# A change to a kernel

A Trainium2 kernel in raw Bass. Each change is traced through the code before it is run; then its result is given, and at the end why.

## The inputs

From the reference program:

~~~python
kernel_name = 'mk_decoder_preln_d1_seqx_r4_e0f460'
~~~

The reference program's inputs, by name, type and shape:

~~~text
x: float32 [16, 256, 512]
ctx_2048: float32 [16, 256, 512]
L0_attn_q_w: float32 [512, 512]
L0_attn_q_b: float32 [512]
L0_attn_k_w: float32 [512, 512]
L0_attn_k_b: float32 [512]
L0_attn_v_w: float32 [512, 512]
L0_attn_v_b: float32 [512]
L0_attn_o_w: float32 [512, 512]
L0_attn_o_b: float32 [512]
L0_xattn_ssm_kernel: float32 [32, 512]
L0_xattn_D: float32 [32]
L0_ffn_w_gate_up: float32 [2816, 512]
L0_ffn_w_down: float32 [512, 1408]
~~~

## The kernel

This version passes the check below. Parts that the changes do not touch are left out, as marked.

~~~python
from contextlib import ExitStack
import concourse.bass as bass
from concourse import mybir
F32 = mybir.dt.float32
F32R = mybir.dt.float32r
F16 = mybir.dt.float16
BF16 = mybir.dt.bfloat16
ALU = mybir.AluOpType
ACT = mybir.ActivationFunctionType
AX_X = mybir.AxisListType.X
P = 128
B, S, D = 16, 256, 512
TT, DT = S // P, D // P
H, HD = 16, 32
HPT = P // HD
# ... lines 16 to 18 left out
VW = HD + 1
VP = HD + 2
NH, HJ = 32, 8
LT = D // P
HB = 8
PAIRS = HJ * (HJ + 1) // 2
WRAP = HJ + HJ // 2
I_FF = 1408
CH = [(0, 512), (512, 512), (1024, 384)]
IT = I_FF // P
QMAX, EPS_Q = 127.0, 1e-8
MAGIC = 1.5 * 2.0 ** 23
def reached(eng, sem, value):
    if not isinstance(value, int) or value > 0:
        eng.wait_ge(sem, value)
def alone(eng, sem):
    eng.wait_ge(sem, 1)
# ... lines 36 to 59 left out
    x1d = nc.dram_tensor("x_after_attention", (B, S, D), F32, kind="Internal").ap()
    with ExitStack() as top:
        eye_f = top.enter_context(nc.sbuf_tensor("eye_f", [P, P], F32))
        eye_b = top.enter_context(nc.sbuf_tensor("eye_b", [P, P], BF16))
# ... lines 64 to 67 left out
def attention(nc, ctx, x, wqT, wkT, wvT, woT, bq, bk, bv, bo, eye, mask, x1d, eye_f, eye_b):
    sb = lambda n, s, d: ctx.enter_context(nc.sbuf_tensor(n, s, d))
    ps = lambda n, s, d: ctx.enter_context(nc.psum_tensor(n, s, d))
    sem = lambda n: ctx.enter_context(nc.semaphore(n))
# ... lines 72 to 170 left out
    with nc.Block() as block:
# ... lines 172 to 255 left out
        def _(pe):
# ... lines 257 to 266 left out
            def job(i, p, n, k, jobs, step, bank, x_done):
# ... lines 268 to 275 left out
                if name == "A":
                    pe.wait_ge(attb_done, (i + off + 1) * HPT)
                    for t in range(DT):
                        mm = nc.tensor.transpose(bank[:, t * P:(t + 1) * P], att[1 - p][:, m, t * P:(t + 1) * P], eye_f[:])
                    mm.then_inc(g_full, 1)
                if name == "QK":
# ... lines 282 to 285 left out
                    for w, side in both:
                        mm = split3(bank[:, side * S:(side + 1) * S],
# ... lines 288 to 291 left out
                if name == "V":
                    q = (p + off) % 2
                    mm = split3(bank[:], lambda t: (xT_hi[q][:, t, m * P:(m + 1) * P], xT_lo[q][:, t, m * P:(m + 1) * P]),
# ... lines 295 to 297 left out
                if name == "O":
# ... lines 299 to 301 left out
                    mm = split3(bank[:], lambda t: (aT_hi[:, m, t, :], aT_lo[:, m, t, :]),
# ... lines 303 to 305 left out
            def scores(hn, h, p):
                reached(pe, exp_done, hn - 1)
                bank, (t, j) = s_ps[h % 2], divmod(h, HPT)
                for q0, w, at in ((0, P, 0), (P, S, P)):
                    nc.tensor.matmul(bank[:, at:at + w], q_st[p][:, j, t, q0:q0 + P], k_st[p][:, j, t, 0:w],
                                     start=True, stop=False)
                    mm = nc.tensor.matmul(bank[:, at + w - P:at + w], eye_b[:], mask_b[:], start=False, stop=True)
                mm.then_inc(s_full, 1)
            def turn(hn, h):
                pe.wait_ge(exp_done, hn + 1)
                reached(pe, plo_done, hn - 1)
                for c in range(3):
                    mm = nc.tensor.transpose(t_ps[h % 2][:, c * P:(c + 1) * P], prob[h % 2][:, c * P:(c + 1) * P], eye_f[:])
                mm.then_inc(t_full, 1)
            def values(hn, h, gn, p):
# ... lines 321 to 324 left out
                for q, tiles in ((0, ((0, 0),)), (1, ((0, 1), (1, 2)))):
                    dst = bank[:, (q * HPT + h % HPT) * VW:(q * HPT + h % HPT + 1) * VW]
                    for kt, c in tiles:
# ... lines 328 to 331 left out
                        mm = nc.tensor.matmul(dst, pl, v_hi[p][:, kt, h, 0:VW], start=False, stop=last)
# ... lines 333 to 369 left out
        def _(act):
# ... lines 371 to 388 left out
            def exps(hn, h):
                act.wait_ge(max_done, hn + 1)
                reached(act, t_full, hn - 1)
                for t, (at, w) in enumerate(((0, P), (P, S))):
                    ins = nc.scalar.activation(prob[h % 2][:, at:at + w], s_ps[h % 2][:, at:at + w], ACT.Exp,
                                               bias=negmax[:, h % 2, t:t + 1])
# ... lines 395 to 425 left out
        def _(dve):
            def low(i, p, n, job, bank, h):
                name, m, off, _, _ = job
                q = (p + off) % 2
                if name == "O":
# ... lines 431 to 433 left out
                    nc.vector.tensor_tensor(x_out[:, m, :], bank[:], x_res[:, m, :], ALU.add).then_inc(g_free, 1)
# ... lines 435 to 451 left out
            def row_stats(i):
                dve.wait_ge(x_loaded, 16 * (i + 1))
                for t in range(TT):
                    ins = nc.vector.bn_stats(stats[:, t, :], x_in[:, t, :])
                ins.then_inc(raw_stats, 1)
                alone(dve, raw_stats)
                dve.wait_ge(raw_stats, i + 1)
                for t in range(TT):
                    ins = nc.vector.bn_aggr(mv[:, t, :], stats[:, t, :])
                ins.then_inc(stats_done, 1)
            def normalise(i, after):
                dve.wait_ge(rstd_done, i + 1)
                reached(dve, g_full, after)
                for t in range(TT):
                    nc.vector.tensor_scalar(x_n[:, t, :], x_in[:, t, :], mv[:, t, 0:1], rstd[:, t:t + 1],
                                            ALU.subtract, ALU.mult).then_inc(xn_done, 1)
# ... lines 468 to 473 left out
            def prob_low(hn, h):
                dve.wait_ge(phi_done, hn + 1)
                nc.vector.tensor_tensor(pT_lo[h % 2][:], t_ps[h % 2][:, 0:PCOL], pT_hi[h % 2][:],
                                        ALU.subtract).then_inc(plo_done, 1)
            def divide(gn, g, p):
                dve.wait_ge(pv_done, (gn + 1) * HPT)
                o = o_ps[:, 0:TT * HPT * VW].rearrange("p (t h c) -> p t h c", t=TT, h=HPT)
                nc.vector.reciprocal(rsum[:, g % 2], o[:, :, :, HD]).then_inc(rsum_done, 1)
# ... lines 482 to 526 left out
            for k, j in enumerate(JOBS_END):
                low(B, 0, n0 + k, j, g_ps[(n0 + k) % G], h0 + his(JOBS_END, k))
def mixer(nc, ctx, x1d, ctxr, kerpad, dvec, w1, w2, anti, out, eye_f, eye_b):
    sb = lambda n, s, d: ctx.enter_context(nc.sbuf_tensor(n, s, d))
    ps = lambda n, s, d: ctx.enter_context(nc.psum_tensor(n, s, d))
    sem = lambda n: ctx.enter_context(nc.semaphore(n))
    OT1, OT2 = w1.shape[0] // P, w2.shape[0] // P
    w1T = sb("w1T", [P, DT, 2 * I_FF], BF16)
    w2T = sb("w2T", [P, IT, D], BF16)
    s1_b = sb("s1_b", [P, 2 * I_FF], F32)
    s2_b = sb("s2_b", [P, D], F32)
# ... lines 538 to 549 stand in the diff
    x_q = sb("x_q", [P, D], F32)
    qT = [sb(f"qT{p}", [P, LT, 2, WRAP * HB], F32) for p in range(2)]
    prod = [sb(f"prod{p}", [P, 2, HJ * HJ * HB], F32) for p in range(2)]
    tree4 = sb("tree4", [P, 2, 4 * HJ * HB], F32)
    tree2 = sb("tree2", [P, 2, 2 * HJ * HB], F32)
# ... lines 555 to 566 stand in the diff
    up = sb("up", [P, I_FF], F32)
    hid = sb("hid", [P, I_FF], F32)
# ... lines 569 to 585 stand in the diff
    y_full, prod_done = sem("y_full"), sem("prod_done")
# ... lines 587 to 596 stand in the diff
        for r in range(4):
            body(r, r % 2)
# ... lines 599 to 605 stand in the diff
        @block.sync
# ... lines 607 to 618 stand in the diff
                sp.dma_start(toep[p][:], kerpad[bass.ds(h, 1)].rearrange("h p f -> p (h f)")).then_inc(toep_loaded[p], 16)
            def load_res(h):
                alone(sp, started)
                reached(sp, x2_done, h)
                for half in range(2):
                    sp.dma_start(x_r[half * 64:half * 64 + 64, :], tokens(x1d, h, half)).then_inc(res_in, 16)
# ... lines 625 to 643 stand in the diff
        def _(pe):
            def conv(h, p, lt):
                if lt == 0:
                    pe.wait_ge(kv_done, h + 1)
                    pe.wait_ge(toep_done, h + 1)
                reached(pe, prod_done, h * LT + lt - 1)
                for half in range(2):
                    for mt in range(lt + 1):
                        mm = nc.tensor.matmul(y_ps[lt % 2][:, half, 0:PAIRS * HB], toep[p][:, (lt - mt) * P:(lt - mt + 1) * P],
                                              kv[p][:, 2 * mt + half, :], start=mt == 0, stop=mt == lt)
                mm.then_inc(y_full, 1)
            def queries(h):
                pe.wait_ge(xq_done, h + 1)
                reached(pe, x2_done, h - 1)
                for t in range(LT):
                    mm = nc.tensor.transpose(a_ps[:, t * P:(t + 1) * P], x_q[:, t * P:(t + 1) * P], eye_f[:])
                mm.then_inc(qt_full, 1)
            def mixed(h, p):
                pe.wait_ge(yT_done, (h + 1) * LT)
                reached(pe, down_done, h - 1)
                pe.wait_ge(qt_done, h + 2 if not (isinstance(h, int) and h == NH - 1) else NH)
                for t in range(LT):
# ... lines 666 to 740 stand in the diff
                q = a_ps[:].rearrange("p (t a c) -> p t a c", t=LT, a=2)
                for a in range(2):
                    nc.scalar.copy(qT[p][:, :, a, 0:64], q[:, :, a])
                    ins = nc.scalar.copy(qT[p][:, :, a, 64:96], q[:, :, a, 0:32])
                ins.then_inc(qt_done, 1)
            def tokens_out(h):
# ... lines 747 to 768 stand in the diff
            def inv_std(done, h, mv, var, var_done, rstd, rstd_done):
                pool.wait_ge(done, h + 1)
                nc.gpsimd.tensor_tensor(var[:], mv[:, 1:2], eps2[:], ALU.add).then_inc(var_done, 1)
                pool.wait_ge(var_done, h + 1)
                nc.gpsimd.tensor_tensor(rstd[:], var[:], half_neg2[:], ALU.pow).then_inc(rstd_done, 1)
            def tree(h, p, lt):
                n, w = h * LT + lt + 1, HJ * HB
                pool.wait_ge(prod_done, n)
                pr = prod[lt % 2]
                nc.gpsimd.tensor_tensor(tree4[:], pr[:, :, 0:4 * w], pr[:, :, 4 * w:8 * w], ALU.add).then_inc(t4_done, 1)
                pool.wait_ge(t4_done, n)
                nc.gpsimd.tensor_tensor(tree2[:], tree4[:, :, 0:2 * w], tree4[:, :, 2 * w:4 * w], ALU.add).then_inc(t2_done, 1)
                pool.wait_ge(t2_done, n)
                if lt == 0:
                    reached(pool, yt_full, h - 1)
                nc.gpsimd.tensor_tensor(yT[p][:, lt, :].rearrange("p (a c) -> p a c", a=2), tree2[:, :, 0:w],
                                        tree2[:, :, w:2 * w], ALU.add).then_inc(yT_done, 1)
            def outs(h, p):
# ... lines 787 to 832 stand in the diff
                                               in1=toep[p][:, 0:P], op0=ALU.mult, op1=ALU.add).then_inc(toep_done, 1)
            def shifted(tile, n, d0, nd):
                w = HJ * HB
                ap = tile[:, :, None, 0:w].broadcast_to([P, n, nd, w])
# ... lines 837 to 846 stand in the diff
                    dve.wait_ge(qt_done, h + 1)
                reached(dve, t4_done, h * LT + lt - 1)
                w = HJ * HB
                y, q, o = y_ps[lt % 2], qT[p][:, lt], prod[lt % 2]
                y4 = y[:, :, 0:4 * w].rearrange("p a (d c) -> p a d c", d=4)
                o_slots = o[:].rearrange("p a (s b) -> p a s b", b=HB)
                nc.vector.tensor_tensor(o[:, :, 0:4 * w].rearrange("p a (d c) -> p a d c", d=4), y4,
                                        shifted(q, 2, 0, 4), ALU.mult)
                ap = o[:, :, 0:3 * w].rearrange("p a (d c) -> p a d c", d=3)
                dims = [list(a) for a in ap.ap]
                dims[2][0] = 9 * HB
                nc.vector.tensor_tensor(bass.AP(ap.tensor, ap.offset + 33 * HB, dims), y4[:, :, 1:4, :],
                                        q[:, :, None, 0:w].broadcast_to([P, 2, 3, w]), ALU.mult)
                y5 = y[:, :, 4 * w:4 * w + w // 2]
# ... lines 861 to 877 stand in the diff
                reached(dve, out_done, h - 1)
# ... lines 879 to 938 stand in the diff
        sem = lambda n: ctx.enter_context(nc.semaphore(n))
        n_all = OT1 + OT2
        raw1 = sb("raw1", [P, OT1, D], F32)
        raw2 = sb("raw2", [P, OT2, I_FF], F32)
        rows = [sb(f"rows{p}", [P, I_FF], F32) for p in range(2)]
        ints = [sb(f"ints{p}", [P, I_FF], BF16) for p in range(2)]
        ones = sb("ones", [P, P], F32)
        diag = [sb(f"diag{p}", [P, P], F32) for p in range(2)]
        wmax, scale, inv = (sb(n, [P, n_all], F32) for n in ("wmax", "scale", "inv"))
        turn_ps = [ps(f"turn_ps{p}", [P, 1024], BF16) for p in range(4)]
        sc_ps = [ps(f"sc_ps{p}", [P, 512], F32) for p in range(2)]
# ... lines 950 to 952 left out
        diag_done, spread, spread_out = sem("diag_done"), sem("spread"), sem("spread_out")
# ... lines 954 to 959 left out
        with nc.Block() as block:
            @block.sync
            def _(sp):
                for g in range(G1):
                    sp.dma_start(raw1[:, g * per:(g + 1) * per], w1[g * per * P:(g + 1) * per * P].rearrange("(t p) d -> p t d", p=P)).then_inc(loaded1, 16)
                    if g == 0:
                        sp.wait_ge(loaded1, 16)
                sp.dma_start(raw2[:], w2.rearrange("(t p) d -> p t d", p=P)).then_inc(loaded2, 16)
                sp.dma_start(anti_s[:], anti).then_inc(small, 16)
                sp.dma_start(d_b[:], dvec.broadcast_to([P, NH])).then_inc(small, 16)
                sp.wait_ge(small, 32)
# ... lines 971 to 976 stand in the diff
            def _(dve):
                groups = [(raw1[:, g * per:(g + 1) * per], g * per, per, loaded1, 16 * (g + 1)) for g in range(G1)]
                groups.append((raw2[:], OT1, OT2, loaded2, 16))
                def scales(k):
                    src, n0, n, s, v = groups[k]
                    cols = slice(n0, n0 + n)
                    dve.wait_ge(s, v)
                    nc.vector.tensor_reduce(wmax[:, cols], src, AX_X, ALU.max, apply_absolute_value=True).then_inc(max_done, 1)
                    dve.wait_ge(max_done, k + 1)
                    nc.vector.tensor_scalar(scale[:, cols], wmax[:, cols], 1.0 / QMAX, EPS_Q, ALU.mult, ALU.max).then_inc(scale_done, 1)
                    dve.wait_ge(scale_done, k + 1)
                    nc.vector.reciprocal(inv[:, cols], scale[:, cols]).then_inc(inv_done, 1)
                def take(k):
# ... lines 990 to 992 left out
                    dst = w1T[:, :, n * P:(n + 1) * P] if n < OT1 else w2T[:, b:b + nb, (n - OT1) * P:(n - OT1 + 1) * P]
                    nc.vector.tensor_copy(dst, src).then_inc(taken, 1)
                for n in range(n_all):
# ... lines 996 to 999 left out
                    nc.vector.tensor_scalar(ints[n % 2][:, 0:width(n)], rows[n % 2][:, 0:width(n)], MAGIC, None,
                                            ALU.subtract).then_inc(int_done, 1)
                    reached(dve, spread, n - 1)
                    nc.vector.tensor_scalar(diag[n % 2][:], eye_f[:], scale[:, n:n + 1], None, ALU.mult).then_inc(diag_done, 1)
                    if n > 0:
                        for k in range(first_piece[n - 1], first_piece[n]):
                            take(k)
                for k in range(first_piece[n_all - 1], len(pieces)):
                    take(k)
            @block.scalar
            def _(act):
# ... lines 1011 to 1017 stand in the diff
                    nc.scalar.activation(rows[n % 2][:, 0:width(n)], raw(n), ACT.Copy, bias=MAGIC,
                                         scale=inv[:, n:n + 1]).then_inc(row_done, 1)
                    if n > 0:
                        spread_copy(n - 1)
                spread_copy(n_all - 1)
            @block.tensor
            def _(pe):
                pe.wait_ge(ones_set, 1)
                for n in range(n_all):
                    pe.wait_ge(int_done, n + 1)
                    for k in range(first_piece[n], first_piece[n + 1]):
                        _, b, nb = pieces[k]
                        reached(pe, taken, k - 3)
                        for t in range(nb):
                            mm = nc.tensor.transpose(turn_ps[k % 4][:, t * P:(t + 1) * P], ints[n % 2][:, (b + t) * P:(b + t + 1) * P], eye_b[:])
                        mm.then_inc(turned, 1)
                    pe.wait_ge(diag_done, n + 1)
                    reached(pe, spread_out, n - 1)
                    nc.tensor.matmul(sc_ps[n % 2][:, 0:P], ones[:], diag[n % 2][:], start=True, stop=True).then_inc(spread, 1)
# ... lines 1037 to 1065 left out
~~~

## The check

Each version is built for the chip and then run in the instruction-level simulator with its race detector on. The run must end, and the outputs must be finite and agree with the reference within bounds. A version can fail by a data race, a semaphore race, a deadlock, NaN or inf, wrong values, a read of memory that it has not written, or a refusal by the build. The simulator fills memory that was never written with NaN and refuses most reads of bytes that still belong to an earlier tile.

## Change 1, to the kernel above

~~~diff
--- before.py
+++ after.py
@@ -538,12 +538,14 @@
     anti_s = sb("anti_s", [P, P], F32)
     d_b = sb("d_b", [P, NH], F32)
     half_neg2 = sb("half_neg2", [P, 1], F32)
+    minus_one = sb("minus_one", [P, 1], F32)
+    least = sb("least", [P, 1], F32)
     eps2 = sb("eps2", [P, 1], F32)
-    ffn_weights(nc, w1, w2, dvec, anti, w1T, w2T, s1_b, s2_b, anti_s, d_b, half_neg2, eps2, eye_f, eye_b, OT1, OT2)
+    ffn_weights(nc, w1, w2, dvec, anti, w1T, w2T, s1_b, s2_b, anti_s, d_b, half_neg2, minus_one, least, eps2, eye_f, eye_b, OT1, OT2)
     tokens = lambda t, h, half: t[half * HB:(half + 1) * HB, bass.ds(h * HJ, HJ), :].rearrange("b i d -> i b d")
-    x_ln = sb("x_ln", [P, D], F32)
+    x_ln = [sb(f"x_ln{p}", [P, D], F32) for p in range(2)]
     x_r = sb("x_r", [P, D], F32)
-    c_in = sb("c_in", [P, LT * 2, WRAP * HB], F32)
+    c_in = [sb(f"c_in{p}", [P, LT * 2, WRAP * HB], F32) for p in range(2)]
     toep = [sb(f"toep{p}", [P, D], F32) for p in range(2)]
     kv = [sb(f"kv{p}", [P, LT * 2, PAIRS * HB], F32) for p in range(2)]
     st2, mv2, var2, rstd2 = sb("st2", [P, 6], F32), sb("mv2", [P, 2], F32), sb("var2", [P, 1], F32), sb("rstd2", [P, 1], F32)
@@ -555,12 +557,12 @@
     yT = [sb(f"yT{p}", [P, LT, P], F32) for p in range(2)]
     x2 = [sb(f"x2_{p}", [P, D], F32) for p in range(2)]
     st3, mv3, var3, rstd3 = sb("st3", [P, 6], F32), sb("mv3", [P, 2], F32), sb("var3", [P, 1], F32), sb("rstd3", [P, 1], F32)
-    x_v = sb("x_v", [P, D], F32)
+    neg_mean = sb("neg_mean", [P, 1], F32)
+    x_c = sb("x_c", [P, D], F32)
     x_t = sb("x_t", [P, D], F32)
     x_i = sb("x_i", [P, D], BF16)
-    amax = sb("amax", [P, 1], F32)
+    amax, vmax, v_rec, x_mul = (sb(n, [P, 1], F32) for n in ("amax", "vmax", "v_rec", "x_mul"))
     sx = [sb(f"sx{p}", [P, 1], F32) for p in range(2)]
-    sx_inv = sb("sx_inv", [P, 1], F32)
     xiT = sb("xiT", [P, DT, P], BF16)
     gate = sb("gate", [P, I_FF], F32)
     silu = sb("silu", [P, I_FF], F32)
@@ -569,17 +571,18 @@
     hid_t = sb("hid_t", [P, I_FF], F32)
     hid_i = sb("hid_i", [P, I_FF], BF16)
     hiT = sb("hiT", [P, IT, P], BF16)
-    hmax, htmp = sb("hmax", [P, 1], F32), sb("htmp", [P, 1], F32)
-    sh = [sb(f"sh{p}", [P, 1], F32) for p in range(2)]
-    sh_rec, sh_inv = sb("sh_rec", [P, 1], F32), sb("sh_inv", [P, 1], F32)
+    hmax3, hmax = sb("hmax3", [P, len(CH)], F32), sb("hmax", [P, 1], F32)
+    sh, sh_rec, sh_inv = (sb(n, [P, 1], F32) for n in ("sh", "sh_rec", "sh_inv"))
     down = sb("down", [P, D], F32)
     y_out = sb("y_out", [P, D], F32)
     y_ps = [ps(f"y_ps{p}", [P, 2, 512], F32) for p in range(2)]
     f_ps = [ps(f"f_ps{p}", [P, 512], F32) for p in range(2)]
     a_ps = ps("a_ps", [P, 512], F32)
     b_ps = ps("b_ps", [P, 1024], BF16)
+    turn_ps = [f_ps[0][:].bitcast(BF16), f_ps[1][:].bitcast(BF16), b_ps[:]]
     started = sem("started")
-    ln_loaded, res_in, ctx_loaded, toep_loaded = sem("ln_loaded"), sem("res_in"), sem("ctx_loaded"), [sem(f"toep_loaded{p}") for p in range(2)]
+    ln_loaded, ctx_loaded, toep_loaded = ([sem(f"{n}{p}") for p in range(2)] for n in ("ln_loaded", "ctx_loaded", "toep_loaded"))
+    res_in = sem("res_in")
     st2_done, mv2_done, var2_done, rstd2_done, xq_done = (sem(n) for n in ("st2_done", "mv2_done", "var2_done", "rstd2_done", "xq_done"))
     kv_done, toep_done = sem("kv_done"), sem("toep_done")
     qt_full, qt_done = sem("qt_full"), sem("qt_done")
@@ -587,10 +590,12 @@
     t4_done, t2_done, yT_done = sem("t4_done"), sem("t2_done"), sem("yT_done")
     yt_full, x2_done = sem("yt_full"), sem("x2_done")
     st3_done, mv3_done, var3_done, rstd3_done = (sem(n) for n in ("st3_done", "mv3_done", "var3_done", "rstd3_done"))
-    xv_done, amax_done, sx_done, sxi_done, xt_done, xi_done = (sem(n) for n in ("xv_done", "amax_done", "sx_done", "sxi_done", "xt_done", "xi_done"))
+    nm_done, xc_done, amax_done, vmax_done, vrec_done, sx_done, xmul_done, xt_done, xi_done = (
+        sem(n) for n in ("nm_done", "xc_done", "amax_done", "vmax_done", "vrec_done", "sx_done", "xmul_done", "xt_done", "xi_done"))
     xi_full, xiT_done = sem("xi_full"), sem("xiT_done")
     f_full, gate_done, silu_done, up_done, hid_done = (sem(n) for n in ("f_full", "gate_done", "silu_done", "up_done", "hid_done"))
-    hmax_done, htmp_done, sh_done, shr_done, shi_done = (sem(n) for n in ("hmax_done", "htmp_done", "sh_done", "shr_done", "shi_done"))
+    hmax3_done, hmax_done, sh_done, shr_done, shi_done = (
+        sem(n) for n in ("hmax3_done", "hmax_done", "sh_done", "shr_done", "shi_done"))
     ht_done, hi_done, hi_full, hiT_done = sem("ht_done"), sem("hi_done"), sem("hi_full"), sem("hiT_done")
     d_full, down_done, out_done, out_stored = sem("d_full"), sem("down_done"), sem("out_done"), sem("out_stored")
     def rounds(eng, body):
@@ -599,7 +604,7 @@
         with eng.Fori(4, NH - 3, 2) as r:
             body(r, 0, loop=True)
             body(r + 1, 1, loop=True)
-        for r in range(NH - 2, NH + 2):
+        for r in range(NH - 2, NH + 3):
             body(r, r % 2)
     live = lambda h, loop: loop or (isinstance(h, int) and 0 <= h < NH)
     with nc.Block() as block:
@@ -607,12 +612,12 @@
         def _(sp):
             def load_prep(h, p):
                 alone(sp, started)
-                reached(sp, xq_done, h)
+                reached(sp, xq_done, h - 1)
                 for half in range(2):
-                    sp.dma_start(x_ln[half * 64:half * 64 + 64, :], tokens(x1d, h, half)).then_inc(ln_loaded, 16)
+                    sp.dma_start(x_ln[p][half * 64:half * 64 + 64, :], tokens(x1d, h, half)).then_inc(ln_loaded[p], 16)
                 alone(sp, started)
-                reached(sp, kv_done, h)
-                sp.dma_start(c_in[:], ctxr[bass.ds(h, 1)].rearrange("h p m c -> p (h m) c")).then_inc(ctx_loaded, 16)
+                reached(sp, kv_done, h - 1)
+                sp.dma_start(c_in[p][:], ctxr[bass.ds(h, 1)].rearrange("h p m c -> p (h m) c")).then_inc(ctx_loaded[p], 16)
             def load_toep(h, p):
                 alone(sp, started)
                 reached(sp, y_full, (h - 1) * LT)
@@ -625,19 +630,20 @@
             sp.sem_inc(started, 1)
             load_prep(0, 0)
             load_toep(0, 0)
+            load_prep(1, 1)
             load_res(0)
             def body(r, p, loop=False):
                 if live(r + 1, loop):
                     load_toep(r + 1, 1 - p)
-                if live(r + 1, loop):
-                    load_prep(r + 1, 1 - p)
+                if live(r + 2, loop):
+                    load_prep(r + 2, p)
+                if live(r - 3, loop):
+                    alone(sp, started)
+                    sp.wait_ge(out_done, r - 2)
+                    for half in range(2):
+                        sp.dma_start(tokens(out, r - 3, half), y_out[half * 64:half * 64 + 64, :]).then_inc(out_stored, 16)
                 if live(r, loop) and not (isinstance(r, int) and r == 0):
                     load_res(r)
-                if live(r - 2, loop):
-                    alone(sp, started)
-                    sp.wait_ge(out_done, r - 1)
-                    for half in range(2):
-                        sp.dma_start(tokens(out, r - 2, half), y_out[half * 64:half * 64 + 64, :]).then_inc(out_stored, 16)
             rounds(sp, body)
             sp.wait_ge(out_stored, 32 * NH)
         @block.tensor
@@ -666,75 +672,110 @@
                     mm = nc.tensor.transpose(a_ps[:, t * P:(t + 1) * P], yT[p][:, t, :], eye_f[:])
                 mm.then_inc(yt_full, 1)
             def hidden_turned(h, part):
+                pe.wait_ge(hi_done, h * 3 + part + 1)
                 if part == 0:
-                    pe.wait_ge(hi_done, h + 1)
-                    pe.wait_ge(xiT_done, h + 1)
+                    pe.wait_ge(gate_done, h * 3 + 3)
+                elif part == 1:
+                    pe.wait_ge(up_done, h * 3 + 3)
                 else:
-                    pe.wait_ge(hiT_done, h * 2 + 1)
-                for k, t in enumerate(range(8) if part == 0 else range(8, IT)):
-                    mm = nc.tensor.transpose(b_ps[:, k * P:(k + 1) * P], hid_i[:, t * P:(t + 1) * P], eye_b[:])
+                    pe.wait_ge(xiT_done, min(h + 2, NH) if isinstance(h, int) else h + 2)
+                for k, t in enumerate(range(4 * part, min(4 * part + 4, IT))):
+                    mm = nc.tensor.transpose(turn_ps[part][:, k * P:(k + 1) * P], hid_i[:, t * P:(t + 1) * P], eye_b[:])
                 mm.then_inc(hi_full, 1)
             def tokens_turned(h):
                 pe.wait_ge(xi_done, h + 1)
-                reached(pe, hiT_done, h * 2)
+                reached(pe, hiT_done, h * 3 - 3)
                 for t in range(DT):
                     mm = nc.tensor.transpose(b_ps[:, t * P:(t + 1) * P], x_i[:, t * P:(t + 1) * P], eye_b[:])
                 mm.then_inc(xi_full, 1)
-            def gate_up(h):
-                pe.wait_ge(xiT_done, h + 1)
-                for c, (at, w) in enumerate(CH):
-                    for side, free in ((0, gate_done), (1, up_done)):
-                        reached(pe, free, h * 3 + c)
-                        for t in range(DT):
-                            mm = nc.tensor.matmul(f_ps[side][:, 0:w], xiT[:, t, :], w1T[:, t, side * I_FF + at:side * I_FF + at + w],
-                                                  start=t == 0, stop=t == DT - 1)
-                        mm.then_inc(f_full, 1)
-            def project_down(h):
-                pe.wait_ge(hiT_done, h * 2 + 2)
-                if isinstance(h, int):
-                    pe.wait_ge(qt_done, min(h + 4, NH))
-                    pe.wait_ge(x2_done, min(h + 2, NH))
-                else:
-                    pe.wait_ge(qt_done, h + 4)
-                for t in range(IT):
+            def gate_up(h, c):
+                at, w = CH[c]
+                if c == 0:
+                    pe.wait_ge(xiT_done, h + 1)
+                for side, free in ((0, gate_done), (1, up_done)):
+                    reached(pe, free, h * 3 + c)
+                    for t in range(DT):
+                        mm = nc.tensor.matmul(f_ps[side][:, 0:w], xiT[:, t, :], w1T[:, t, side * I_FF + at:side * I_FF + at + w],
+                                              start=t == 0, stop=t == DT - 1)
+                    mm.then_inc(f_full, 1)
+            def project_down(h, part):
+                pe.wait_ge(hiT_done, h * 3 + part + 1)
+                if part == 0:
+                    if isinstance(h, int):
+                        pe.wait_ge(qt_done, min(h + 4, NH))
+                        pe.wait_ge(x2_done, min(h + 2, NH))
+                    else:
+                        pe.wait_ge(qt_done, h + 4)
+                for t in range(4 * part, min(4 * part + 4, IT)):
                     mm = nc.tensor.matmul(a_ps[:], hiT[:, t, :], w2T[:, t, :], start=t == 0, stop=t == IT - 1)
-                mm.then_inc(d_full, 1)
+                if part == 2:
+                    mm.then_inc(d_full, 1)
             queries(0)
             def body(r, p, loop=False):
+                conv_live, down_live = live(r, loop), live(r - 2, loop)
+                if conv_live:
+                    conv(r, p, 0)
+                if down_live:
+                    gate_up(r - 2, 0)
+                if conv_live:
+                    conv(r, p, 1)
+                if down_live:
+                    gate_up(r - 2, 1)
                 if live(r - 1, loop):
                     mixed(r - 1, 1 - p)
-                if live(r, loop):
-                    conv(r, p, 0)
-                    conv(r, p, 1)
-                if live(r - 2, loop):
-                    hidden_turned(r - 2, 0)
-                if live(r, loop):
+                if down_live:
+                    gate_up(r - 2, 2)
+                if conv_live:
                     conv(r, p, 2)
-                if live(r - 2, loop):
-                    hidden_turned(r - 2, 1)
                 if live(r + 1, loop):
                     queries(r + 1)
-                if live(r, loop):
+                if conv_live:
                     conv(r, p, 3)
-                if live(r - 2, loop):
-                    project_down(r - 2)
                 if live(r - 1, loop):
                     tokens_turned(r - 1)
-                    gate_up(r - 1)
+                if down_live:
+                    hidden_turned(r - 2, 0)
+                    hidden_turned(r - 2, 1)
+                    project_down(r - 2, 0)
+                    hidden_turned(r - 2, 2)
+                    project_down(r - 2, 1)
+                    project_down(r - 2, 2)
             rounds(pe, body)
         @block.scalar
         def _(act):
-            def round_hidden(h, p):
-                act.wait_ge(shi_done, h + 1)
-                nc.scalar.activation(hid_t[:], hid[:], ACT.Copy, bias=MAGIC, scale=sh_inv[:, 0:1]).then_inc(ht_done, 1)
-                act.wait_ge(ht_done, h + 1)
-                reached(act, hi_full, h * 2)
-                nc.scalar.activation(hid_i[:], hid_t[:], ACT.Copy, bias=-MAGIC).then_inc(hi_done, 1)
+            def center(h, p):
+                act.wait_ge(nm_done, h + 1)
+                nc.scalar.activation(x_c[:], x2[p][:], ACT.Identity, bias=neg_mean[:, 0:1]).then_inc(xc_done, 1)
+            def round_tokens(h):
+                act.wait_ge(xmul_done, h + 1)
+                nc.scalar.activation(x_t[:], x_c[:], ACT.Copy, bias=MAGIC, scale=x_mul[:, 0:1]).then_inc(xt_done, 1)
+                act.wait_ge(xt_done, h + 1)
+                reached(act, xi_full, h)
+                nc.scalar.activation(x_i[:], x_t[:], ACT.Copy, bias=-MAGIC).then_inc(xi_done, 1)
+            def round_hidden(h):
+                def scaled(c):
+                    at, w = CH[c]
+                    if c == 0:
+                        act.wait_ge(shi_done, h + 1)
+                    nc.scalar.activation(hid_t[:, at:at + w], hid[:, at:at + w], ACT.Copy, bias=MAGIC,
+                                         scale=sh_inv[:, 0:1]).then_inc(ht_done, 1)
+                def whole(c):
+                    at, w = CH[c]
+                    act.wait_ge(ht_done, h * 3 + c + 1)
+                    reached(act, hi_full, h * 3 + c - 2)
+                    nc.scalar.activation(hid_i[:, at:at + w], hid_t[:, at:at + w], ACT.Copy, bias=-MAGIC).then_inc(hi_done, 1)
+                scaled(0)
+                scaled(1)
+                whole(0)
+                scaled(2)
+                whole(1)
+                whole(2)
             def hidden_out(h, part):
-                act.wait_ge(hi_full, h * 2 + part + 1)
+                act.wait_ge(hi_full, h * 3 + part + 1)
                 reached(act, d_full, h)
-                t0, n = ((0, 8), (8, IT - 8))[part]
-                nc.scalar.copy(hiT[:, t0:t0 + n, :], b_ps[:, 0:n * P].rearrange("p (t c) -> p t c", t=n)).then_inc(hiT_done, 1)
+                n = min(4, IT - 4 * part)
+                nc.scalar.copy(hiT[:, 4 * part:4 * part + n, :],
+                               turn_ps[part][:, 0:n * P].rearrange("p (t c) -> p t c", t=n)).then_inc(hiT_done, 1)
             def queries_out(h, p):
                 act.wait_ge(qt_full, h + 1)
                 reached(act, prod_done, (h - 1) * LT)
@@ -747,22 +788,29 @@
                 act.wait_ge(xi_full, h + 1)
                 reached(act, f_full, h * 6)
                 nc.scalar.copy(xiT[:], b_ps[:, 0:D].rearrange("p (t c) -> p t c", t=DT)).then_inc(xiT_done, 1)
-            def silus(h, p):
-                for c, (at, w) in enumerate(CH):
-                    act.wait_ge(gate_done, h * 3 + c + 1)
-                    reached(act, hid_done, h * 3 + c - 2)
-                    nc.scalar.activation(silu[:, at:at + w], gate[:, at:at + w], ACT.Silu, scale=sx[p][:, 0:1]).then_inc(silu_done, 1)
+            def silus(h, p, c):
+                at, w = CH[c]
+                act.wait_ge(gate_done, h * 3 + c + 1)
+                reached(act, hid_done, h * 3 + c - 2)
+                nc.scalar.activation(silu[:, at:at + w], gate[:, at:at + w], ACT.Silu, scale=sx[p][:, 0:1]).then_inc(silu_done, 1)
             queries_out(0, 0)
             def body(r, p, loop=False):
                 if live(r - 2, loop):
-                    round_hidden(r - 2, p)
-                    hidden_out(r - 2, 0)
-                    hidden_out(r - 2, 1)
+                    for c in range(len(CH)):
+                        silus(r - 2, p, c)
+                if live(r - 1, loop):
+                    center(r - 1, 1 - p)
                 if live(r + 1, loop):
                     queries_out(r + 1, 1 - p)
                 if live(r - 1, loop):
+                    round_tokens(r - 1)
+                if live(r - 2, loop):
+                    round_hidden(r - 2)
+                if live(r - 1, loop):
                     tokens_out(r - 1)
-                    silus(r - 1, 1 - p)
+                if live(r - 2, loop):
+                    for part in range(3):
+                        hidden_out(r - 2, part)
             rounds(act, body)
         @block.gpsimd
         def _(pool):
@@ -787,46 +835,58 @@
                 pool.wait_ge(down_done, h + 1)
                 reached(pool, out_stored, h * 32)
                 nc.gpsimd.tensor_tensor(y_out[:], down[:], x2[p][:], ALU.add).then_inc(out_done, 1)
-            def hiddens(h):
-                for c, (at, w) in enumerate(CH):
-                    pool.wait_ge(silu_done, h * 3 + c + 1)
-                    pool.wait_ge(up_done, h * 3 + c + 1)
-                    if c == 0:
-                        reached(pool, ht_done, h)
-                    nc.gpsimd.tensor_tensor(hid[:, at:at + w], silu[:, at:at + w], up[:, at:at + w], ALU.mult).then_inc(hid_done, 1)
+            def hiddens(h, c):
+                at, w = CH[c]
+                pool.wait_ge(silu_done, h * 3 + c + 1)
+                pool.wait_ge(up_done, h * 3 + c + 1)
+                reached(pool, ht_done, h * 3 + c - 2)
+                nc.gpsimd.tensor_tensor(hid[:, at:at + w], silu[:, at:at + w], up[:, at:at + w], ALU.mult).then_inc(hid_done, 1)
+            def negate_mean(h):
+                pool.wait_ge(mv3_done, h + 1)
+                nc.gpsimd.tensor_tensor(neg_mean[:], mv3[:, 0:1], minus_one[:], ALU.mult).then_inc(nm_done, 1)
             inv_std(mv2_done, 0, mv2, var2, var2_done, rstd2, rstd2_done)
             def body(r, p, loop=False):
-                if live(r - 1, loop):
-                    inv_std(mv3_done, r - 1, mv3, var3, var3_done, rstd3, rstd3_done)
-                if live(r, loop):
-                    tree(r, p, 0)
+                conv_live, ffn_live = live(r, loop), live(r - 2, loop)
+                if live(r - 3, loop):
+                    outs(r - 3, 1 - p)
                 if live(r + 1, loop):
                     inv_std(mv2_done, r + 1, mv2, var2, var2_done, rstd2, rstd2_done)
-                if live(r, loop):
+                if conv_live:
+                    tree(r, p, 0)
+                if ffn_live:
+                    hiddens(r - 2, 0)
+                if conv_live:
                     tree(r, p, 1)
+                if live(r - 1, loop):
+                    negate_mean(r - 1)
+                    inv_std(mv3_done, r - 1, mv3, var3, var3_done, rstd3, rstd3_done)
+                if ffn_live:
+                    hiddens(r - 2, 1)
+                    hiddens(r - 2, 2)
+                if conv_live:
                     tree(r, p, 2)
                     tree(r, p, 3)
-                if live(r - 2, loop):
-                    outs(r - 2, p)
-                if live(r - 1, loop):
-                    hiddens(r - 1)
             rounds(pool, body)
         @block.vector
         def _(dve):
             def row_stats(h, x, st, st_done, mv, mv_done):
+                count = h + 1
+                if not isinstance(h, int):
+                    dve.lower_val(count)
                 nc.vector.bn_stats(st[:], x[:]).then_inc(st_done, 1)
                 alone(dve, st_done)
-                dve.wait_ge(st_done, h + 1)
+                dve.wait_ge(st_done, count)
                 nc.vector.bn_aggr(mv[:], st[:]).then_inc(mv_done, 1)
+            def ln_stats(h, p):
+                dve.wait_ge(ln_loaded[p], 16 * (h + 2 - p))
+                row_stats(h, x_ln[p], st2, st2_done, mv2, mv2_done)
             def prepare(h, p):
-                dve.wait_ge(ln_loaded, 32 * (h + 1))
-                row_stats(h, x_ln, st2, st2_done, mv2, mv2_done)
-                dve.wait_ge(ctx_loaded, 16 * (h + 1))
-                w = HJ * HB
+                dve.wait_ge(ctx_loaded[p], 8 * (h + 2 - p))
+                w, c = HJ * HB, c_in[p]
                 nc.vector.tensor_tensor(kv[p][:, :, 0:4 * w].rearrange("p m (d c) -> p m d c", d=4),
-                                        c_in[:, :, None, 0:w].broadcast_to([P, 2 * LT, 4, w]),
-                                        shifted(c_in, 2 * LT, 0, 4), ALU.mult)
-                nc.vector.tensor_tensor(kv[p][:, :, 4 * w:], c_in[:, :, 0:w // 2], c_in[:, :, w // 2:w],
+                                        c[:, :, None, 0:w].broadcast_to([P, 2 * LT, 4, w]),
+                                        shifted(c, 2 * LT, 0, 4), ALU.mult)
+                nc.vector.tensor_tensor(kv[p][:, :, 4 * w:], c[:, :, 0:w // 2], c[:, :, w // 2:w],
                                         ALU.mult).then_inc(kv_done, 1)
                 dve.wait_ge(toep_loaded[p], 8 * (h + 2 - p))
                 nc.vector.scalar_tensor_tensor(out=toep[p][:, 0:P], in0=anti_s[:], scalar=d_b[:, bass.ds(h, 1)],
@@ -837,10 +897,10 @@
                 dims = [list(a) for a in ap.ap]
                 dims[2][0] = HB
                 return bass.AP(ap.tensor, ap.offset + d0 * HB, dims)
-            def normalise(h):
+            def normalise(h, p):
                 dve.wait_ge(rstd2_done, h + 1)
                 reached(dve, qt_full, h)
-                nc.vector.tensor_scalar(x_q[:], x_ln[:], mv2[:, 0:1], rstd2[:, 0:1], ALU.subtract, ALU.mult).then_inc(xq_done, 1)
+                nc.vector.tensor_scalar(x_q[:], x_ln[p][:], mv2[:, 0:1], rstd2[:, 0:1], ALU.subtract, ALU.mult).then_inc(xq_done, 1)
             def products(h, p, lt):
                 dve.wait_ge(y_full, h * LT + lt + 1)
                 if lt == 0:
@@ -861,17 +921,21 @@
                 nc.vector.tensor_tensor(o_slots[:, :, 32:60:9, :], y5.rearrange("p a (i b) -> p a i b", b=HB),
                                         q[:, :, w // 2:w].rearrange("p a (i b) -> p a i b", b=HB), ALU.mult)
                 nc.vector.tensor_tensor(o[:, :, 60 * HB:], y5, q[:, :, 0:w // 2], ALU.mult).then_inc(prod_done, 1)
+            def hidden_max(h, c):
+                at, w = CH[c]
+                dve.wait_ge(hid_done, h * 3 + c + 1)
+                nc.vector.tensor_reduce(hmax3[:, c:c + 1], hid[:, at:at + w], AX_X, ALU.max,
+                                        apply_absolute_value=True).then_inc(hmax3_done, 1)
             def hidden_scale(h, p):
-                dve.wait_ge(hid_done, 3 * (h + 1))
-                nc.vector.tensor_reduce(hmax[:], hid[:], AX_X, ALU.max, apply_absolute_value=True).then_inc(hmax_done, 1)
+                dve.wait_ge(hmax3_done, 3 * (h + 1))
+                nc.vector.tensor_reduce(hmax[:], hmax3[:], AX_X, ALU.max).then_inc(hmax_done, 1)
                 dve.wait_ge(hmax_done, h + 1)
-                nc.vector.tensor_scalar(htmp[:], hmax[:], sx[p][:, 0:1], 1.0 / QMAX, ALU.mult, ALU.mult).then_inc(htmp_done, 1)
-                dve.wait_ge(htmp_done, h + 1)
-                nc.vector.tensor_scalar(sh[p][:], htmp[:], EPS_Q, None, ALU.max).then_inc(sh_done, 1)
+                nc.vector.scalar_tensor_tensor(out=sh[:], in0=hmax[:], scalar=sx[p][:, 0:1], in1=least[:],
+                                               op0=ALU.mult, op1=ALU.max).then_inc(sh_done, 1)
                 dve.wait_ge(sh_done, h + 1)
-                nc.vector.reciprocal(sh_rec[:], sh[p][:]).then_inc(shr_done, 1)
+                nc.vector.reciprocal(sh_rec[:], sh[:]).then_inc(shr_done, 1)
                 dve.wait_ge(shr_done, h + 1)
-                nc.vector.tensor_tensor(sh_inv[:], sh_rec[:], sx[p][:], ALU.mult).then_inc(shi_done, 1)
+                nc.vector.tensor_scalar(sh_inv[:], sx[p][:], sh_rec[:, 0:1], QMAX, ALU.mult, ALU.mult).then_inc(shi_done, 1)
             def second_residual(h, p):
                 dve.wait_ge(yt_full, h + 1)
                 dve.wait_ge(res_in, 32 * (h + 1))
@@ -879,60 +943,74 @@
                 nc.vector.tensor_tensor(x2[p][:], a_ps[:], x_r[:], ALU.add).then_inc(x2_done, 1)
                 dve.wait_ge(x2_done, h + 1)
                 row_stats(h, x2[p], st3, st3_done, mv3, mv3_done)
-            def round_tokens(h, p):
+            def token_max(h):
+                dve.wait_ge(xc_done, h + 1)
+                nc.vector.tensor_reduce(amax[:], x_c[:], AX_X, ALU.max, apply_absolute_value=True).then_inc(amax_done, 1)
+            def token_scale(h, p):
+                dve.wait_ge(amax_done, h + 1)
                 dve.wait_ge(rstd3_done, h + 1)
-                nc.vector.tensor_scalar(x_v[:], x2[p][:], mv3[:, 0:1], rstd3[:, 0:1], ALU.subtract, ALU.mult).then_inc(xv_done, 1)
-                dve.wait_ge(xv_done, h + 1)
-                nc.vector.tensor_reduce(amax[:], x_v[:], AX_X, ALU.max, apply_absolute_value=True).then_inc(amax_done, 1)
-                dve.wait_ge(amax_done, h + 1)
-                nc.vector.tensor_scalar(sx[p][:], amax[:], 1.0 / QMAX, EPS_Q, ALU.mult, ALU.max).then_inc(sx_done, 1)
-                dve.wait_ge(sx_done, h + 1)
-                nc.vector.reciprocal(sx_inv[:], sx[p][:]).then_inc(sxi_done, 1)
-                dve.wait_ge(sxi_done, h + 1)
-                nc.vector.tensor_scalar(x_t[:], x_v[:], sx_inv[:, 0:1], MAGIC, ALU.mult, ALU.add).then_inc(xt_done, 1)
-                dve.wait_ge(xt_done, h + 1)
-                reached(dve, xi_full, h)
-                nc.vector.tensor_scalar(x_i[:], x_t[:], MAGIC, None, ALU.subtract).then_inc(xi_done, 1)
-            def down_scaled(h, p):
+                nc.vector.scalar_tensor_tensor(out=vmax[:], in0=amax[:], scalar=rstd3[:, 0:1], in1=least[:],
+                                               op0=ALU.mult, op1=ALU.max).then_inc(vmax_done, 1)
+                dve.wait_ge(vmax_done, h + 1)
+                nc.vector.reciprocal(v_rec[:], vmax[:]).then_inc(vrec_done, 1)
+                nc.vector.tensor_scalar(sx[p][:], vmax[:], 1.0 / QMAX, None, ALU.mult).then_inc(sx_done, 1)
+                dve.wait_ge(vrec_done, h + 1)
+                nc.vector.tensor_scalar(x_mul[:], rstd3[:], v_rec[:, 0:1], QMAX, ALU.mult, ALU.mult).then_inc(xmul_done, 1)
+            def down_scaled(h):
                 dve.wait_ge(d_full, h + 1)
                 reached(dve, out_done, h)
-                nc.vector.scalar_tensor_tensor(out=down[:], in0=a_ps[:], scalar=sh[p][:, 0:1], in1=s2_b[:],
+                nc.vector.scalar_tensor_tensor(out=down[:], in0=a_ps[:], scalar=sh[:, 0:1], in1=s2_b[:],
                                                op0=ALU.mult, op1=ALU.mult).then_inc(down_done, 1)
-            def gate_up_scaled(h):
-                for c, (at, w) in enumerate(CH):
-                    dve.wait_ge(f_full, h * 6 + 2 * c + 1)
-                    reached(dve, silu_done, h * 3 + c - 2)
-                    nc.vector.tensor_tensor(gate[:, at:at + w], f_ps[0][:, 0:w], s1_b[:, at:at + w], ALU.mult).then_inc(gate_done, 1)
-                    dve.wait_ge(f_full, h * 6 + 2 * c + 2)
-                    reached(dve, hid_done, h * 3 + c - 2)
-                    nc.vector.tensor_tensor(up[:, at:at + w], f_ps[1][:, 0:w], s1_b[:, I_FF + at:I_FF + at + w],
-                                            ALU.mult).then_inc(up_done, 1)
+            def gate_up_scaled(h, c):
+                at, w = CH[c]
+                dve.wait_ge(f_full, h * 6 + 2 * c + 1)
+                reached(dve, silu_done, h * 3 + c - 2)
+                nc.vector.tensor_tensor(gate[:, at:at + w], f_ps[0][:, 0:w], s1_b[:, at:at + w], ALU.mult).then_inc(gate_done, 1)
+                dve.wait_ge(f_full, h * 6 + 2 * c + 2)
+                reached(dve, hid_done, h * 3 + c - 2)
+                nc.vector.tensor_tensor(up[:, at:at + w], f_ps[1][:, 0:w], s1_b[:, I_FF + at:I_FF + at + w],
+                                        ALU.mult).then_inc(up_done, 1)
+            ln_stats(0, 0)
             prepare(0, 0)
-            normalise(0)
+            normalise(0, 0)
             def body(r, p, loop=False):
-                if live(r - 2, loop):
-                    hidden_scale(r - 2, p)
+                conv_live, ffn_live = live(r, loop), live(r - 2, loop)
+                if live(r - 3, loop):
+                    down_scaled(r - 3)
+                if live(r + 1, loop):
+                    ln_stats(r + 1, 1 - p)
+                if conv_live:
+                    products(r, p, 0)
+                if ffn_live:
+                    gate_up_scaled(r - 2, 0)
+                if live(r + 1, loop):
+                    normalise(r + 1, 1 - p)
+                if conv_live:
+                    products(r, p, 1)
+                if ffn_live:
+                    gate_up_scaled(r - 2, 1)
                 if live(r - 1, loop):
                     second_residual(r - 1, 1 - p)
-                if live(r, loop):
-                    products(r, p, 0)
+                if ffn_live:
+                    gate_up_scaled(r - 2, 2)
+                    hidden_max(r - 2, 0)
+                if live(r - 1, loop):
+                    token_max(r - 1)
+                if ffn_live:
+                    hidden_max(r - 2, 1)
+                if live(r - 1, loop):
+                    token_scale(r - 1, 1 - p)
+                if conv_live:
+                    products(r, p, 2)
+                if ffn_live:
+                    hidden_max(r - 2, 2)
+                    hidden_scale(r - 2, p)
                 if live(r + 1, loop):
                     prepare(r + 1, 1 - p)
-                if live(r - 1, loop):
-                    round_tokens(r - 1, 1 - p)
-                if live(r, loop):
-                    products(r, p, 1)
-                if live(r + 1, loop):
-                    normalise(r + 1)
-                if live(r, loop):
-                    products(r, p, 2)
+                if conv_live:
                     products(r, p, 3)
-                if live(r - 2, loop):
-                    down_scaled(r - 2, p)
-                if live(r - 1, loop):
-                    gate_up_scaled(r - 1)
             rounds(dve, body)
-def ffn_weights(nc, w1, w2, dvec, anti, w1T, w2T, s1_b, s2_b, anti_s, d_b, half_neg2, eps2, eye_f, eye_b, OT1, OT2):
+def ffn_weights(nc, w1, w2, dvec, anti, w1T, w2T, s1_b, s2_b, anti_s, d_b, half_neg2, minus_one, least, eps2, eye_f, eye_b, OT1, OT2):
     with ExitStack() as ctx:
         sb = lambda n, s, d: ctx.enter_context(nc.sbuf_tensor(n, s, d))
         ps = lambda n, s, d: ctx.enter_context(nc.psum_tensor(n, s, d))
@@ -971,6 +1049,8 @@
             @block.gpsimd
             def _(pool):
                 nc.gpsimd.memset(half_neg2[:], -0.5)
+                nc.gpsimd.memset(minus_one[:], -1.0)
+                nc.gpsimd.memset(least[:], QMAX * EPS_Q)
                 nc.gpsimd.memset(eps2[:], EPS_LN)
                 nc.gpsimd.memset(ones[:], 1.0).then_inc(ones_set, 1)
             @block.vector
@@ -1011,7 +1091,7 @@
                 def spread_copy(n):
                     act.wait_ge(spread, n + 1)
                     dst = s1_b[:, n * P:(n + 1) * P] if n < OT1 else s2_b[:, (n - OT1) * P:(n - OT1 + 1) * P]
-                    nc.scalar.copy(dst, sc_ps[n % 2][:, 0:P]).then_inc(spread_out, 1)
+                    nc.scalar.activation(dst, sc_ps[n % 2][:, 0:P], ACT.Copy, scale=1.0 if n < OT1 else 1.0 / QMAX).then_inc(spread_out, 1)
                 for n in range(n_all):
                     act.wait_ge(inv_done, min(n // per, 2) + 1)
                     reached(act, int_done, n - 1)
~~~

### Trace

1. The hunks in order.
   - Constants `minus_one` and `least` are added and passed to `ffn_weights`. `x_ln` and `c_in` become pairs.
   - `x_v` becomes `x_c`. New small tiles are `neg_mean`, `vmax`, `v_rec`, `x_mul` and `hmax3`; `sh` becomes single.
   - `turn_ps` views `f_ps[0]`, `f_ps[1]` and `b_ps` as bf16. `ln_loaded` and `ctx_loaded` become per parity.
   - `rounds` runs one trip longer.
   - Sync: prep is loaded two rounds ahead and the store is three rounds behind.
   - PE: `gate_up` moves to r-2, split by chunk; hidden transposes and down projection come in three parts.
   - ACT: centring and token rounding move here; hidden rounding goes by chunk.
   - Pool: `hiddens` by chunk, `negate_mean`, `outs(r-3)`.
   - DVE: reordered, with new scale arithmetic.
   - `s2_b` is scaled by `1.0 / QMAX`.

2. Rounds and liveness. With NH=32, the first trips are 0..3, `Fori(4, 29, 2)` covers 4..29, and the tail is 30..34. In the loop r+2 is at most 31 and r-3 at least 1, so `loop=True` is right. At r=34, r-3=31, so the last row block is stored and `out_stored` reaches 32*32. Closed.

3. Per-parity load counts. Each `load_prep` adds 32 to `ln_loaded[p]` and 16 to `ctx_loaded[p]`. For h=0, p=0 the wait is 16*2=32; h=1, p=1: 32; h=2, p=0: 64; h=31, p=1: 512, which is 16 loads. `8 * (h + 2 - p)` gives 16, 16, 32, 256. Could a later load's increments meet an earlier wait? Load h waits `xq_done` at h-1, that is `normalise(h-2)`, which follows the earlier wait; ctx waits `kv_done` h-1 likewise. The same waits protect the overwritten buffers. `load_prep(r + 2, p)` keeps the parity. Closed.

4. Space. The mixer's tiles come to roughly 156 KiB a partition (w1T 22528 bytes, five rows of 5632, kv 18432, and so on), well under 208 KiB. PSUM stays at 4+2+1+1 = 8 banks, since `turn_ps` is a view; 1024 bf16 equals 512 fp32.

5. Do transposes into `f_ps` collide? `hidden_turned(h,0)` waits `gate_done` 3h+3, so DVE has read chunk 2 of `f_ps[0]`; part 1 waits `up_done` 3h+3. ACT's `hidden_out` reads them. The next `gate_up(h+1,0)` follows `project_down(h,2)`, which waited `hiT_done` 3h+3. ACT reading part 0 while PE writes part 1 uses separate banks. The data is protected, and the matmuls there begin with `start=t == 0`.

6. `b_ps`. Part 2 waits `xiT_done` h+2, so `tokens_out(h+1)` has been read; at h=31 `min` gives 32. `tokens_turned(h)` waits `hiT_done` 3h-3, all parts of h-2, the last hidden user. For h=1 that wait vanishes, yet PE's `gate_up(0,0)` waited `xiT_done` 1 in the same round. Closed.

7. `a_ps`. Loop round r: `mixed(r-1)` waits `down_done` r-2, so `down_scaled(r-3)` has read; `queries(r+1)` waits `x2_done` r; `project_down(r-2)` waits `qt_done` r+2. First trip: `queries(1)` has no `x2_done` wait, but `xq_done` 2 comes from `normalise(1)`, issued after `products(0,0)`, which waited `qt_done` 1. Tail r=33: no `mixed` runs, so who orders `project_down(31)` after `down_scaled(30)`? PE waits `hiT_done` 94, which needs `hi_done`, then `shi_done` 32, then `hidden_scale(31)`, placed after `down_scaled(30)` on DVE. Ordered.

8. Hidden chunks. `hiddens(h,c)` waits `ht_done` 3h+c-2, exactly `scaled(c)` of h-1, and that followed `shi_done`, hence every `hidden_max(h-1)`. `hid_i` waits `hi_full` 3h+c-2, the part of the same columns (512 = 4 tiles; 384 = 3). `hiT` waits `d_full` h. `hmax3` is complete by `hmax3_done` 3(h+1). `sh_inv` for h+1 follows all `hid_done` of h+1, hence all `ht_done` of h. `sh` is read by `down_scaled(h)` before `hidden_scale(h+1)` on the same engine, and the `hmax_done` h+2 wait there, on a reduce issued after that read, covers it.

9. Token path. `x_c` is rewritten by `center(h)`; DVE's read of h-1 precedes `xmul_done` h, which ACT awaited. `neg_mean` for h needs `mv3_done` h+1, issued after DVE awaited `xc_done` h. Is `rstd3` or `x_mul` overwritten early? `second_residual(h)` waits `yt_full` h+1; PE's `mixed(h)` follows `tokens_turned(h-1)`, which waited `xi_done` h, hence `x_mul(h-1)` was finished and read. `sx_done` no longer has a waiter: ACT reads `sx[p]` after `gate_done` of h, incremented a round later on DVE's strict FIFO. `hidden_scale` comes after `hid_done`, which came from that silu, so its read is ordered too. `x_i` waits `xi_full` h.

10. `x2[p]` for h waits `out_done` h-1, so `outs(h-2)` has run, at the start of Pool's same round h+1. `y_out` waits `out_stored` 32h. `down` waits `out_done` h. Closed.

11. Deadlock, middle round r. PE: conv0, gate_up0, conv1, gate_up1, mixed, gate_up2, conv2, queries, conv3, tokens, hidden.
   - DVE's products0, scaled0, normalise, products1, scaled1, `second_residual` consume in the same order.
   - ACT's third silu needs scaled2, which needs gate_up2, after mixed; mixed needs only `yT_done` 4r from the prior round.
   - Pool's hiddens0 needs silu 0; `negate_mean` needs `second_residual`; then `center`, `token_max`, `token_scale`.
   - `products(r,2)` needs conv2, which needs only `prod_done` 4r+1.
   - `round_hidden` needs `hidden_scale`, ahead of `prepare`. PE's `tokens_turned` needs `xi_done`, then ACT's `tokens_out` precedes `hidden_out`, matching PE's part-2 wait.
   - Sync: `load_toep(r+1)` needs conv(r-1); the store needs `outs(r-3)`; `load_res(r)` needs `x2_done` r. No cycle.

12. `kv[1-p]` rewritten by `prepare(r+1)`: DVE waited `y_full` for all of r-1 in `products(r-1,3)`. Closed by that line.

13. Arithmetic. vmax = max(amax·rstd, 127e-8), sx = vmax/127, x_mul = rstd·127/vmax; this matches the old scale. sh = max(hmax·sx, 127e-8) is 127 times the old one; `s2_b` carries 1/127 in exchange, and sh_inv = sx·127/sh. Rounding through MAGIC is kept. `least` and `minus_one` are written by Pool's memsets in the weight block, before use.

14. Operands. `scalar_tensor_tensor` with [P,1] SBUF inputs starting at partition 0 raises no quadrant issue. Identity with a pointer bias and Copy with a pointer scale fit what the Trainium skill says of ACTIVATE. `dve.lower_val(count)` is a builder call whose result is dropped; the count wait still follows, and its definition is not printed.

15. Weighing: no fault was found. The riskiest new access is the hidden transposes into `f_ps`; `pe.wait_ge(gate_done, h * 3 + 3)`, `pe.wait_ge(up_done, h * 3 + 3)` and the `hiT_done` waits in `project_down` close it. The remaining doubt is in `lower_val` and `bitcast`. The forecast is a pass.

Verdict before the run: it passes the check (chance of passing: 84 in 100).

### Result

The version passed the check.

## Why change 1 passed

A near version failed with a data race:

~~~text
PsumBankConflict: PSUM bank conflict (core 0): Activation READ(b_ps) and the earlier PE WRITE(b_ps) both use PSUM bank 7, partitions 0-31, and nothing orders them: the earlier instruction is PE instruction #6934 and engine Activation is only synchronized with PE instructions through #6930.
Prior Instruction I-6726 :  PE Matmult out=[dt.bfloat16@b_ps_set+896:[[1024, 128], [1, 128]]] in=[dt.bfloat16@eye_b_set:[[128, 128], [1, 128]], dt.bfloat16@hid_i_set+384:[[1408, 128], [1, 128]]] start_tensor_calc=True stop_tensor_calc=True is_transpose=True tile_size=(128, 128) tile_position=(0, 0)  update:S[hi_full]++1
[cut]
~~~

From that version to this one (the hunks that bear on the fault; one other is left out):

~~~diff
--- before.py
+++ after.py
@@ -580,4 +580,5 @@
     a_ps = ps("a_ps", [P, 512], F32)
     b_ps = ps("b_ps", [P, 1024], BF16)
+    turn_ps = [f_ps[0][:].bitcast(BF16), f_ps[1][:].bitcast(BF16), b_ps[:]]
     started = sem("started")
     ln_loaded, ctx_loaded, toep_loaded = ([sem(f"{n}{p}") for p in range(2)] for n in ("ln_loaded", "ctx_loaded", "toep_loaded"))
@@ -673,16 +674,16 @@
             def hidden_turned(h, part):
                 pe.wait_ge(hi_done, h * 3 + part + 1)
-                if part == 1:
+                if part == 0:
+                    pe.wait_ge(gate_done, h * 3 + 3)
+                elif part == 1:
+                    pe.wait_ge(up_done, h * 3 + 3)
+                else:
                     pe.wait_ge(xiT_done, min(h + 2, NH) if isinstance(h, int) else h + 2)
-                    reached(pe, hiT_done, h * 3 - 1)
-                else:
-                    reached(pe, hiT_done, h * 3 if part == 0 else h * 3 + 1)
-                half = 512 * (1 - part % 2)
                 for k, t in enumerate(range(4 * part, min(4 * part + 4, IT))):
-                    mm = nc.tensor.transpose(b_ps[:, half + k * P:half + (k + 1) * P], hid_i[:, t * P:(t + 1) * P], eye_b[:])
+                    mm = nc.tensor.transpose(turn_ps[part][:, k * P:(k + 1) * P], hid_i[:, t * P:(t + 1) * P], eye_b[:])
                 mm.then_inc(hi_full, 1)
             def tokens_turned(h):
                 pe.wait_ge(xi_done, h + 1)
-                reached(pe, hiT_done, h * 3 - 4)
+                reached(pe, hiT_done, h * 3 - 3)
                 for t in range(DT):
                     mm = nc.tensor.transpose(b_ps[:, t * P:(t + 1) * P], x_i[:, t * P:(t + 1) * P], eye_b[:])
@@ -773,7 +774,7 @@
                 act.wait_ge(hi_full, h * 3 + part + 1)
                 reached(act, d_full, h)
-                n, half = min(4, IT - 4 * part), 512 * (1 - part % 2)
+                n = min(4, IT - 4 * part)
                 nc.scalar.copy(hiT[:, 4 * part:4 * part + n, :],
-                               b_ps[:, half:half + n * P].rearrange("p (t c) -> p t c", t=n)).then_inc(hiT_done, 1)
+                               turn_ps[part][:, 0:n * P].rearrange("p (t c) -> p t c", t=n)).then_inc(hiT_done, 1)
             def queries_out(h, p):
                 act.wait_ge(qt_full, h + 1)
~~~

The easiest place to break was `b_ps`, a single 2 KiB bank shared by the token transposes, `tokens_out` and the hidden transposes. On PE, `tokens_turned(r - 1)` is followed at once by `hidden_turned(r - 2, 0)`.

In the near version part 0 wrote the upper half of `b_ps` (`half = 512`) without waiting for `xiT_done`; only part 1 did. The message's write at `b_ps_set+896` with `hid_i_set+384` is t = 3 of part 0 (512 + 3·128). It is instruction #6934, four past #6930, up to which Activation was synchronized. The read is likely `tokens_out` on columns 0 to 511, released by `xi_full`. Disjoint columns do not help: the PSUM page forbids two engines on one bank and quadrant at once, and the message reports exactly that.

Now parts 0 and 1 go to the `f_ps` banks, behind `pe.wait_ge(gate_done, h * 3 + 3)` and `pe.wait_ge(up_done, h * 3 + 3)`. Part 2 alone uses `b_ps`, behind `xiT_done` at h + 2, so `tokens_out(h + 1)` has finished reading. `tokens_turned` waits `hiT_done` at `h * 3 - 3`, all three parts of h - 2. The next `gate_up` into `f_ps` follows the `hiT_done` waits of `project_down`. Chip behaviour: not run.

The trace in hindsight. The forecast was right. Step 6 decided it, with step 5 for the new banks.

Step 11: "mixed needs only `yT_done` 4r from the prior round" is false. `mixed(r - 1)` also waits `down_done` r - 2, given by `down_scaled(r - 3)` at the start of DVE's round r, and `qt_done` r + 1. Neither closes a cycle, since the first needs `d_full` r - 2 from the prior round and the second `queries(r)` from the prior round.

Step 4: "roughly 156 KiB" recounts to about 151 KiB from the printed mixer shapes and the two identity tiles; the conclusion stands.

The pass settles the doubts of steps 14 and 15: `lower_val` and `bitcast` build and simulate. Step 14 rested on an unprinted definition.

To carry over. When PE transposes for two purposes share one PSUM bank, check that each write waits for the other engine's read of the whole bank, since disjoint column halves do not separate them.
